# A change to a kernel

A Trainium2 kernel in raw Bass. Each change is traced through the code before it is run; then its result is given, and at the end why.

## The inputs

From the reference program:

~~~python
kernel_name = 'mk_adaln_ffn_d2_seqx_r8_1f5007'
~~~

The reference program's inputs, by name, type and shape:

~~~text
x: float32 [64, 32, 512]
cond_128: float32 [64, 128]
fside_S_0: float32 [32]
L0_cond_weight: float32 [32, 8, 9]
L0_cond_c_weight: float32 [32, 128]
L0_ffn_weight: float32 [512, 512]
L1_cond_W0: float32 [128, 128]
L1_cond_b0: float32 [128]
L1_cond_W1: float32 [128, 128]
L1_cond_b1: float32 [128]
L1_cond_W2: float32 [128, 8]
L1_cond_b2: float32 [8]
L1_cond_weight: float32 [8, 32, 32, 1]
L1_cond_bias_k: float32 [8, 32]
L1_ffn_kernel: bool [512, 512]
L1_ffn_scale: float32 []
~~~

## The kernel

This version passes the check below. Parts that the changes do not touch are left out, as marked.

~~~python
from contextlib import ExitStack
import concourse.bass as bass
from concourse import mybir
P = 128
F32 = mybir.dt.float32
F32R = mybir.dt.float32r
F16 = mybir.dt.float16
U8 = mybir.dt.uint8
ALU = mybir.AluOpType
ACT = mybir.ActivationFunctionType
AX_X = mybir.AxisListType.X
QMAX = 127.0
HALF_BIAS = 1536.0
ROUND = 1.5 * 2.0 ** 23 + 0x6600
TINY = 1.2e-38
def adaln_ffn(nc, x, cond, fside, conv_w, cond_w, ffn0_w, w0, b0, w1, b1, w2, b2, mix_w, mix_b,
              ffn1_w, ffn1_scale, out):
    B, C, L = x.shape
    D = cond.shape[1]
    _, CG, TAPS = conv_w.shape
    G = C // CG
    NK = w2.shape[1]
    NB = P // C
    NT = B // NB
    LC = L // P
    PAD = TAPS // 2
    SH = 2
    MS = (TAPS + 1) // SH
    CH = C // 2
    GH = G // 2
    NR = P // (CH * SH)
    HL = L // SH
    XW = L + 2 * PAD
    OL = P // C
    OH = C // OL
    NQ = B * C // 512
    NX = 2
    NX1 = 6
    NH = 3
    WARM = (9, 8)
    assert D == P and CH * SH == C and NR == 4 and MS * SH == TAPS + 1 and NT == 16 and NQ == 4
    x_rows = x.rearrange("b c l -> (b c) l")
    out_rows = out.rearrange("b c l -> (b c) l")
    with ExitStack() as ctx:
        def sb(name, shape, dt=F32):
            return ctx.enter_context(nc.sbuf_tensor(name, shape, dt))
        def sem(name):
            return ctx.enter_context(nc.semaphore(name))
        ident = sb("ident", [P, P])
# ... lines 50 to 56 left out
        fold = sb("fold", [C, CH])
# ... lines 58 to 61 left out
        conv_spread = sb("conv_spread", [C, SH, MS, G, CG, SH])
# ... lines 63 to 66 left out
        cond_raw = sb("cond_raw", [B, D])
        cond_w_raw = sb("cond_w_raw", [C, D])
        cond_T = sb("cond_T", [D, B])
        cond_wT = sb("cond_wT", [D, C, SH])
        q_raw = sb("q_raw", [P, LC, L])
# ... lines 72 to 75 left out
        w_scale = sb("w_scale", [P, L])
# ... lines 77 to 79 left out
        w0_sb = sb("w0_sb", [D, P])
        w1_sb = sb("w1_sb", [P, P])
        w2_sb = sb("w2_sb", [P, NK])
        b0_col = sb("b0_col", [P, 1])
        b1_col = sb("b1_col", [P, 1])
# ... lines 85 to 91 left out
        aggb = sb("aggb", [B, 2, C], F32R)
        aggb_row = sb("aggb_row", [2, B * C], F32R)
# ... lines 94 to 113 left out
        z_lo = sb("z_lo", [P, NH, L], F32R)
        res = sb("res", [P, 4, L])
        ps = ctx.enter_context(nc.psum_tensor("ps", [P, 8, 512], F32))
        Y = [ps[:, r, :] for r in range(NR)]
        TURN, ACC, Z, FIN = ps[:, 4, :], ps[:, 5, :], ps[:, 6, :], ps[:, 7, :]
        SMALL = Z
        QTURN = [ACC, TURN, FIN, ACC]
        WSC = ps[:, 2:4, 256:512]
        warm_set = sem("warm_set"); pads_set = sem("pads_set"); consts_set = sem("consts_set")
        ident_part = sem("ident_part"); ident_ready = sem("ident_ready"); ident_h_ready = sem("ident_h_ready")
        mask_part = sem("mask_part"); mask_ready = sem("mask_ready"); fold_ready = sem("fold_ready"); gelu_table = sem("gelu_table")
        rowm_part = sem("rowm_part"); rowm_ready = sem("rowm_ready"); low_high_ready = sem("low_high_ready")
        mix_zeroed = sem("mix_zeroed"); sign_ready = sem("sign_ready"); spread_zeroed = sem("spread_zeroed")
        cond_in = sem("cond_in"); cond_w_in = sem("cond_w_in"); conv_in = sem("conv_in"); fside_in = sem("fside_in")
        q_in = [sem(f"q_in{a}") for a in range(LC)]
        sign_in = sem("sign_in"); scale_in = sem("scale_in")
        w0_in = sem("w0_in"); b0_in = sem("b0_in"); w1_in = sem("w1_in"); b1_in = sem("b1_in")
        w2_in = sem("w2_in"); b2_in = sem("b2_in"); mixk_in = sem("mixk_in"); mixb_in = sem("mixb_in")
        cond_turned = sem("cond_turned"); cond_copied = sem("cond_copied")
# ... lines 133 to 141 left out
        wq_ready = sem("wq_ready"); wsc_mm = sem("wsc_mm"); wsc_ready = sem("wsc_ready")
        x_in = [[[sem(f"x_in{s}{q}{h}") for h in range(2)] for q in range(2)] for s in range(NX)]
        xr_in = [sem(f"xr_in{s}") for s in range(4)]
        stored = [sem(f"stored{s}") for s in range(4)]
        conv_done = sem("conv_done"); y_ready = sem("y_ready"); max_done = sem("max_done")
        swap_done = sem("swap_done"); both_done = sem("both_done"); cscale_done = sem("cscale_done")
        cinv_done = sem("cinv_done"); nscale_done = sem("nscale_done"); nhigh_done = sem("nhigh_done")
        ascale_done = sem("ascale_done"); quant_done = sem("quant_done"); turn_done = sem("turn_done")
# ... lines 150 to 152 left out
        res_ready = sem("res_ready")
        def need(eng, s, value):
            if value > 0:
                eng.wait_ge(s, value)
        def slot(t):
            return t // 4 % NX
        def mix_block(b, ol):
            return mix[C * b:C * (b + 1), :, C * b + ol:C * (b + 1):OL]
        def agg_block(b, ol, src=FIN):
            return src[C * ol:C * (ol + 1), :].rearrange("p (o t b) -> p b t o", o=OH, b=NB)[:, b]
        def load_shift(eng, t, s):
            q, h = t // 2 % 2, t % 2
            eng.dma_start(xs[64 * h + s:64 * (h + 1):SH, slot(t), q, :, PAD - s:PAD - s + L],
                          x[NB * t:NB * (t + 1)].rearrange("b c l -> c b l")).then_inc(x_in[slot(t)][q][h], 16)
        block = ctx.enter_context(nc.Block())
        @block.sync
        def _(sp):
            def load_x(t, s):
                need(sp, conv_done, t // 2 - 2 * NX + 1)
                load_shift(sp, t, s)
            def load_rows(t):
                need(sp, x1_ready, t - 3)
                sp.dma_start(xr[:, t % 4, :], x_rows[P * t:P * (t + 1), :]).then_inc(xr_in[t % 4], 16)
            def store(t):
                sp.wait_ge(res_ready, t + 1)
                sp.dma_start(out_rows[P * t:P * (t + 1), :], res[:, t % 4, :]).then_inc(stored[t % 4], 16)
            sp.dma_start(conv_raw[:], conv_w).then_inc(conv_in, 16)
            sp.wait_ge(pads_set, 2)
            load_x(0, 0)
            load_x(0, 1)
            for a in range(LC):
                if a == 0:
                    sp.wait_ge(x_in[0][0][0], 32)
                if a == 2:
                    sp.wait_ge(x_in[0][0][1], 32)
                sp.dma_start(q_raw[:, a, :], ffn0_w[P * a:P * (a + 1), :]).then_inc(q_in[a], 16)
            sp.wait_ge(q_in[0], 16)
            load_x(2, 0)
            sp.wait_ge(q_in[1], 16)
            load_x(2, 1)
            sp.wait_ge(q_in[2], 16)
            load_x(3, 0)
            sp.wait_ge(q_in[3], 16)
            load_x(3, 1)
            sp.wait_ge(x_in[0][1][0], 32)
            load_rows(0)
            sp.dma_start(sign_raw[:], ffn1_w.rearrange("(a p) f -> p a f", p=P)).then_inc(sign_in, 16)
            sp.wait_ge(x_in[0][1][1], 32)
            load_rows(1)
            sp.dma_start(scale_col[:], ffn1_scale.partition_broadcast(P)).then_inc(scale_in, 16)
            sp.wait_ge(xr_in[0], 16)
            load_x(4, 0)
            sp.wait_ge(sign_in, 16)
            load_x(4, 1)
            sp.wait_ge(xr_in[1], 16)
            load_x(5, 0)
            load_x(5, 1)
            sp.wait_ge(x_in[1][0][0], 32)
            load_rows(2)
            load_rows(3)
            sp.wait_ge(x_in[1][0][1], 32)
            load_x(6, 0)
            sp.wait_ge(xr_in[2], 16)
            load_x(6, 1)
            sp.wait_ge(xr_in[3], 16)
            load_x(7, 0)
            load_x(7, 1)
            for t in range(4, NT + 5):
                if t + 4 < NT:
                    load_x(t + 4, 0)
                    load_x(t + 4, 1)
                if t < NT:
                    load_rows(t)
                if 0 <= t - 5 < NT:
                    store(t - 5)
            for s in range(4):
                sp.wait_ge(stored[s], 16 * (NT // 4))
        @block.tensor
        def _(pe):
            def warm(n, out):
                for _ in range(n):
                    pe.matmul(out, ones_h[:, 0:P], ones_h[:, 0:out.shape[-1]], start=True, stop=True)
            def hidden1():
                pe.wait_ge(w0_in, 16)
                pe.matmul(SMALL[:, 0:B], w0_sb[:], cond_T[:, 0:B], start=True, stop=True).then_inc(h_mm, 1)
            def hidden2():
                pe.wait_ge(h_ready, 1)
                pe.wait_ge(w1_in, 16)
                pe.matmul(SMALL[:, B:2 * B], w1_sb[:], hid[:, 0, :], start=True, stop=True).then_inc(h_mm, 1)
            def logits():
                pe.wait_ge(h_ready, 2)
                pe.wait_ge(w2_in, 16)
                pe.matmul(SMALL[0:B, 2 * B:2 * B + NK], hid[:, 1, :], w2_sb[:], start=True, stop=True)\
                  .then_inc(logits_mm, 1)
            def ffn0_weights(a):
                pe.wait_ge(q_rounded, a + 1)
                need(pe, wq_ready, a - 2)
                for ih in range(2):
                    for p in range(2):
                        first = 4 * P * ih + 2 * p
                        mm = pe.transpose(QTURN[a].bitcast(F16)[:, P * (2 * ih + p):P * (2 * ih + p + 1)],
                                          q_round[:, a, :].bitcast(F16)[:, first:first + 4 * P - 3:4], ident_h[:])
                mm.then_inc(q_turned, 1)
            def ffn0_scales():
                pe.wait_ge(q_scales, 2)
                for a in range(LC):
                    mm = pe.matmul(WSC[:, a // 2, P * (a % 2):P * (a % 2 + 1)],
                                   q_max[:, 1, a:a + 1].to_broadcast([P, P]), ident[:],
                                   start=True, stop=True)
                mm.then_inc(wsc_mm, 1)
            def attention():
                pe.wait_ge(att_ready, 1)
                pe.transpose(SMALL[0:NK, 3 * B:4 * B], att[:, 2, :], ident[0:B, 0:B]).then_inc(att_turned, 1)
            def mixing_weights():
                pe.wait_ge(att_copied, 1)
                pe.wait_ge(mixk_in, 16)
                pe.wait_ge(mixb_in, 16)
                pe.matmul(SMALL[0:B, 4 * B:4 * B + C], att_T[:], mixb[:], start=True, stop=True).then_inc(aggb_mm, 1)
                for h in range(OH):
                    mm = pe.matmul(FIN[:, B * h:B * (h + 1)],
                                   mixk[:, OL * h:OL * (h + 1), :].rearrange("k o c -> k (o c)"), att_T[:],
                                   start=True, stop=True)
                mm.then_inc(agg_mm, 1)
            def spread_bias(n, last_turn):
                pe.wait_ge(aggb_rows, 32)
                pe.wait_ge(consts_set, 3)
                if n == 0:
                    pe.wait_ge(agg_copied, 2)
                else:
                    pe.wait_ge(xq_ready, last_turn + 1)
                pe.matmul(FIN if n == 0 else TURN, ones_r[:], aggb_row[:, 512 * n:512 * (n + 1)], start=True, stop=True).then_inc(bc_mm, 1)
            def conv_inputs(n, qs):
                for q in qs:
                    for h in range(2):
                        pe.wait_ge(x_in[n % NX][q][h], 32 * (n // NX + 1))
                need(pe, y_ready, 2 * (4 * n + 2 * qs[0]))
            def conv_step(n, qs, m):
                for r in range(NR):
                    for j in range(NB):
                        mm = pe.matmul(Y[r][C * j:C * (j + 1), HL * qs[0]:HL * (qs[-1] + 1)],
                                       conv_st[C * r:C * (r + 1), m].rearrange("k o p -> k (o p)"),
                                       xs[C * r:C * (r + 1), n % NX, qs[0]:qs[-1] + 1, j, SH * m:SH * m + L - 1:SH],
                                       start=(m == 0), stop=(m == MS - 1), tile_position=(C * r, C * j))
                return mm
            def conv(n, qs):
                conv_inputs(n, qs)
                for m in range(MS):
                    mm = conv_step(n, qs, m)
                mm.then_inc(conv_done, 1)
            def turn_tile(t):
                pe.wait_ge(quant_done, t + 1)
                need(pe, xq_ready, t)
                if t in (4, 5, 6):
                    pe.wait_ge(bc_copied, t - 2)
                for g in range(2):
                    for ih in range(2):
                        first = 2 * P * ih
                        turned = TURN[:, 2 * P * ih:2 * P * (ih + 1)].rearrange("i (p j g o) -> i g p j o", p=SH, j=NB, g=2)
                        mm = pe.matmul(turned[:, g], rounded[:, t % 4, g, :].bitcast(F16)[:, first:first + 2 * P:2],
                                       ident_p[:], start=True, stop=True)
                mm.then_inc(turn_done, 1)
            def ffn0_tile(t):
                pe.wait_ge(xq_ready, t + 1)
                need(pe, delta_ready, t)
                for c in range(LC):
                    mm = pe.matmul(ACC, xq[:, t % 2, P * c:P * (c + 1)], wq[:, c, :], start=(c == 0), stop=(c == LC - 1))
                mm.then_inc(ffn0_done, 1)
            def mix_tile(t):
                pe.wait_ge(x1_ready, t + 1)
                need(pe, z_ready, t)
                for c in range(LC):
                    mm = pe.matmul(Z[:, P * c:P * (c + 1)], x1[:, t % NX1, P * c:P * (c + 1)], mix[:, t, :],
                                   start=True, stop=True)
                mm.then_inc(mix_done, 1)
            def ffn1_tile(t):
                pe.wait_ge(hi_ready, t + 1)
                need(pe, res_ready, t)
                for c in range(LC):
                    pe.matmul(FIN, z_hi[:, t % NH, P * c:P * (c + 1)], sign[:, c, :], start=(c == 0), stop=False)
                pe.wait_ge(lo_ready, t + 1)
                for c in range(LC):
                    mm = pe.matmul(FIN, z_lo[:, t % NH, P * c:P * (c + 1)], sign[:, c, :], start=False,
                                   stop=(c == LC - 1))
                mm.then_inc(ffn1_done, 1)
            pe.wait_ge(warm_set, 1)
            warm(WARM[0], ACC)
            pe.wait_ge(fold_ready, 1)
            pe.wait_ge(spread_ready, SH * SH)
            for p in range(SH):
                for m in range(MS):
                    at = CH * (MS * p + m)
                    mm = pe.matmul(FIN[0:2 * C, at:at + CH], conv_spread[:, p, m].rearrange("o g c s -> o (g c s)"), fold[:],
                                   start=True, stop=True)
            mm.then_inc(conv_turned, 1)
            pe.wait_ge(ident_ready, 1)
            pe.wait_ge(cond_in, 16)
            pe.wait_ge(cond_w_in, 16)
            pe.transpose(TURN[:, 0:B], cond_raw[:], ident[0:B, 0:B])
            pe.transpose(TURN[:, B:B + C], cond_w_raw[:], ident[0:C, 0:C]).then_inc(cond_turned, 1)
            warm(WARM[1], ACC)
            pe.wait_ge(conv_copied, 2)
            conv_inputs(0, [0])
            conv_step(0, [0], 0)
            pe.wait_ge(cond_copied, 2)
            hidden1()
            conv_step(0, [0], 1)
            pe.wait_ge(fside_copied, 1)
            for g in range(2):
                for j in range(NB):
                    pe.matmul(FIN[C * j:C * (j + 1), 256 + NT * g:256 + NT * (g + 1)],
                              cond_wT[:, CH * g:CH * (g + 1)].rearrange("d o p -> d (o p)"),
                              cond_T[:, j:B:NB], start=True, stop=False, tile_position=(0, C * j))
                for j in range(NB):
                    mm = pe.matmul(FIN[C * j:C * (j + 1), 256 + NT * g:256 + NT * (g + 1)],
                                   fside_rep[:, CH * g:CH * (g + 1)].rearrange("a o p -> a (o p)"),
                                   ones[0:1, 0:NT], start=False, stop=True, tile_position=(0, C * j))
            mm.then_inc(ctx_ready, 1)
            conv_step(0, [0], 2)
            hidden2()
            conv_step(0, [0], 3)
            conv_step(0, [0], 4).then_inc(conv_done, 1)
            logits()
            pe.wait_ge(ident_h_ready, 2)
            ffn0_weights(0)
            ffn0_weights(1)
            pe.wait_ge(bias_copied, 1)
            ffn0_weights(2)
            ffn0_weights(3)
            attention()
            pe.wait_ge(y_ready, 4)
            ffn0_scales()
            pe.wait_ge(wq_ready, 3)
            mixing_weights()
            pe.wait_ge(wsc_ready, 1)
            conv_inputs(0, [1])
            for m in range(MS - 2):
                conv_step(0, [1], m)
            pe.wait_ge(wq_ready, LC)
            turn_tile(0)
            conv_step(0, [1], MS - 2)
            conv_step(0, [1], MS - 1).then_inc(conv_done, 1)
            ffn0_tile(0)
            turn_tile(1)
            ffn0_tile(1)
            pe.wait_ge(agg_copied, 2)
            pe.wait_ge(agg_spread, NB)
            spread_bias(0, 1)
            mix_tile(0)
            pe.wait_ge(bc_copied, 1)
            pe.wait_ge(sign_ready, 1)
            for t in range(4, NT + 5):
# ... lines 404 to 416 left out
        def _(dve):
            dve.memset(xs[:].rearrange("p n q b w -> p (n q b) w")[:, :, 0:PAD], 0.0).then_inc(pads_set, 1)
            dve.memset(xs[:].rearrange("p n q b w -> p (n q b) w")[:, :, PAD + L - 1:XW], 0.0).then_inc(pads_set, 1)
            dve.memset(ones_h[:], 1.0).then_inc(warm_set, 1)
            dve.memset(conv_spread[:].rearrange("o p m g c s -> o (p m g c s)"), 0.0).then_inc(spread_zeroed, 1)
            dve.memset(ones[:], 1.0).then_inc(consts_set, 1)
            dve.memset(ones_r[:].bitcast(F32), 1.0).then_inc(consts_set, 1)
            dve.memset(half_col[:], -HALF_BIAS).then_inc(consts_set, 1)
            def conv_weights():
                dve.wait_ge(ident_ready, 1)
                dve.tensor_tensor(fold[:], ident[0:C, 0:CH], ident[0:C, CH:C], ALU.add).then_inc(fold_ready, 1)
                dve.wait_ge(mask_ready, 1)
                dve.wait_ge(conv_in, 16)
                dve.wait_ge(spread_zeroed, 1)
                for p in range(SH):
                    for s in range(SH):
                        ms = [m for m in range(MS) if 0 <= SH * m + s - p < TAPS]
                        first = SH * ms[0] + s - p
                        taps = conv_raw[:, :, first:first + SH * len(ms) - 1:SH].rearrange("o c m -> o m c")
                        own = group_mask[:].unsqueeze(1).unsqueeze(3).to_broadcast([C, len(ms), G, CG])
                        dve.tensor_tensor(conv_spread[:, p, ms[0]:ms[-1] + 1, :, :, s],
                                          taps.unsqueeze(2).to_broadcast([C, len(ms), G, CG]), own, ALU.mult)\
                           .then_inc(spread_ready, 1)
            def conv_copy():
                dve.wait_ge(conv_turned, 1)
                for h in range(2):
                    dve.tensor_copy(conv_st[64 * h:64 * (h + 1)],
                                    FIN[0:2 * C, 0:SH * MS * CH].rearrange("k (p m o) -> k m o p", p=SH, m=MS))\
                       .then_inc(conv_copied, 1)
            def conv_bias():
                dve.wait_ge(ctx_ready, 1)
                dve.tensor_copy(bias_col[:], FIN[:, 256:256 + 2 * NT].rearrange("r (g t) -> r g t", g=2)).then_inc(bias_copied, 1)
            def ffn0_maximum(a):
                dve.wait_ge(q_in[a], 16)
                dve.tensor_reduce(q_max[:, 0, a:a + 1], q_raw[:, a, :], AX_X, ALU.max, apply_absolute_value=True)\
                   .then_inc(q_maxima, 1)
            def ffn0_inverses(h):
                a = slice(2 * h, 2 * h + 2)
                dve.wait_ge(q_maxima, 2 * h + 2)
                dve.tensor_scalar(q_max[:, 2, a], q_max[:, 0, a], 1.0 / QMAX, TINY, ALU.mult, ALU.max).then_inc(q_floored, 1)
                dve.tensor_scalar(q_max[:, 1, a], q_max[:, 0, a], 1.0 / QMAX, None, ALU.mult).then_inc(q_scales, 1)
                dve.wait_ge(q_floored, h + 1)
                dve.reciprocal(q_inv[:, a], q_max[:, 2, a]).then_inc(q_inverted, 1)
            def ffn0_scales():
                dve.wait_ge(wsc_mm, 1)
                dve.tensor_copy(w_scale[:].rearrange("p (h f) -> p h f", h=2), WSC).then_inc(wsc_ready, 1)
            def softmax_first():
                dve.wait_ge(logits_mm, 1)
                dve.wait_ge(b2_in, 16)
                dve.tensor_tensor(att[:, 0, :], SMALL[0:B, 2 * B:2 * B + NK], b2_rows[:], ALU.add).then_inc(soft_step, 1)
                dve.wait_ge(soft_step, 1)
                dve.tensor_reduce(att_s[:, 0:1], att[:, 0, :], AX_X, ALU.max).then_inc(soft_step, 1)
                dve.wait_ge(soft_step, 2)
                dve.tensor_scalar(att_s[:, 1:2], att_s[:, 0:1], -1.0, None, ALU.mult).then_inc(soft_step, 1)
            def softmax_second():
                dve.wait_ge(exp_ready, 1)
                dve.reciprocal(att_s[:, 3:4], att_s[:, 2:3]).then_inc(soft_step, 1)
                dve.wait_ge(soft_step, 4)
                dve.tensor_scalar(att[:, 2, :], att[:, 1, :], att_s[:, 3:4], None, ALU.mult).then_inc(att_ready, 1)
            def attention_copy():
                dve.wait_ge(att_turned, 1)
                dve.tensor_copy(att_T[:], SMALL[0:NK, 3 * B:4 * B]).then_inc(att_copied, 1)
            def mixed_bias():
                dve.wait_ge(aggb_mm, 1)
                dve.tensor_copy(aggb[:, 0, :], SMALL[0:B, 4 * B:4 * B + C]).then_inc(aggb_hi, 1)
                dve.wait_ge(aggb_hi, 1)
                dve.tensor_tensor(aggb[:, 1, :], SMALL[0:B, 4 * B:4 * B + C], aggb[:, 0, :].bitcast(F32), ALU.subtract)\
                   .then_inc(aggb_lo, 1)
            def mixing_weights():
                dve.wait_ge(mix_zeroed, 1)
                dve.wait_ge(agg_mm, 1)
                for ol in range(2, OL):
                    for b in range(NB):
                        last = dve.tensor_copy(mix_block(b, ol), agg_block(b, ol))
                last.then_inc(agg_copied, 1)
            def maxima(t):
                q, h = t // 2 % 2, t % 2
                dve.wait_ge(y_ready, 2 * t + 2)
                need(dve, quant_done, t - 3)
                dve.tensor_reduce(row_max[:, q, h, :], ysb[:, t % 4], AX_X, ALU.max, apply_absolute_value=True)\
                   .then_inc(max_done, 1)
            def scales(t, n):
                q, hs = t // 2 % 2, slice(t % 2, t % 2 + n)
                flat = lambda a: a[:, q, hs, :].rearrange("r h g -> r (h g)")
                done = t + n
                dve.wait_ge(max_done, done)
                dve.stream_shuffle(flat(row_swap), flat(row_max), [i ^ 1 for i in range(32)]).then_inc(swap_done, n)
                dve.wait_ge(swap_done, done)
                dve.scalar_tensor_tensor(out=flat(row_both), in0=flat(row_max), scalar=QMAX * TINY, in1=flat(row_swap),
                                         op0=ALU.max, op1=ALU.max).then_inc(both_done, n)
                dve.wait_ge(both_done, done)
                dve.tensor_scalar(flat(c_scale), flat(row_both), 1.0 / QMAX, None, ALU.mult).then_inc(cscale_done, n)
                dve.wait_ge(cscale_done, done)
                dve.reciprocal(flat(c_inv), flat(c_scale)).then_inc(cinv_done, n)
                dve.stream_shuffle(flat(n_scale), flat(c_scale), [2 * (i % 16) for i in range(32)]).then_inc(nscale_done, n)
                dve.wait_ge(nscale_done, done)
                dve.tensor_scalar(n_high[:, q, hs], n_scale[:, q, hs, 1], low_high[:, 1:2], None, ALU.mult)\
                   .then_inc(nhigh_done, n)
                dve.wait_ge(nhigh_done, done)
                dve.scalar_tensor_tensor(out=a_scale[:, t:t + n], in0=n_scale[:, q, hs, 0], scalar=low_high[:, 0:1],
                                         in1=n_high[:, q, hs], op0=ALU.mult, op1=ALU.add).then_inc(ascale_done, n)
            def dequantise(t):
                dve.wait_ge(ffn0_done, t + 1)
                dve.wait_ge(ascale_done, t + 1)
                need(dve, x1_ready, t - 1)
                dve.scalar_tensor_tensor(out=delta[:, t % 2, :], in0=ACC, scalar=a_scale[:, t:t + 1],
                                         in1=w_scale[:], op0=ALU.mult, op1=ALU.mult).then_inc(delta_ready, 1)
            def mix_bias(t):
                dve.wait_ge(mix_done, t + 1)
                dve.wait_ge(bc_copied, t // 4 + 1)
                need(dve, hi_ready, t - 1)
                need(dve, lo_ready, t - 1)
                dve.tensor_tensor(z[:, t % 2, :].rearrange("p (c r) -> p c r", c=LC),
                                  Z.rearrange("p (c r) -> p c r", c=LC),
                                  aggb_bc[:, t:t + 1, :].to_broadcast([P, LC, P]), ALU.add).then_inc(z_ready, 1)
            def result(t):
                dve.wait_ge(ffn1_done, t + 1)
                need(dve, stored[t % 4], 16 * (t // 4))
                dve.scalar_tensor_tensor(out=res[:, t % 4, :], in0=FIN, scalar=scale_col[:, 0:1],
                                         in1=x1[:, t % NX1, :], op0=ALU.mult, op1=ALU.add).then_inc(res_ready, 1)
            conv_weights()
            conv_copy()
            dve.wait_ge(cond_turned, 1)
            dve.tensor_copy(cond_T[:], TURN[:, 0:B]).then_inc(cond_copied, 1)
            dve.tensor_copy(cond_wT[:], TURN[:, B:B + C].unsqueeze(2).to_broadcast([D, C, SH])).then_inc(cond_copied, 1)
            dve.wait_ge(fside_in, 16)
            dve.tensor_copy(fside_rep[:], fside_row[:].unsqueeze(2).to_broadcast([1, C, SH])).then_inc(fside_copied, 1)
            dve.wait_ge(rowm_ready, 1)
            dve.tensor_reduce(low_high[:], row_mask[:].rearrange("r (k h) -> r h k", h=2), AX_X, ALU.add)\
               .then_inc(low_high_ready, 1)
            dve.wait_ge(low_high_ready, 1)
            ffn0_maximum(0)
            ffn0_maximum(1)
            ffn0_inverses(0)
            conv_bias()
            ffn0_maximum(2)
            ffn0_maximum(3)
            ffn0_inverses(1)
            softmax_first()
            maxima(0)
            softmax_second()
            maxima(1)
            attention_copy()
            scales(0, 2)
            ffn0_scales()
            mixed_bias()
            mixing_weights()
            dequantise(0)
            maxima(2)
            dequantise(1)
            maxima(3)
            scales(2, 2)
            dve.wait_ge(scale_in, 16)
            for t in range(4, NT + 5):
# ... lines 571 to 579 left out
                    maxima(t + 1)
                if 2 <= t - 2 < NT:
                    dequantise(t - 2)
        @block.scalar
        def _(act):
            act.dma_start(cond_raw[:], cond).then_inc(cond_in, 16)
            act.dma_start(cond_w_raw[:], cond_w).then_inc(cond_w_in, 16)
            act.wait_ge(pads_set, 2)
            load_shift(act, 1, 0)
            load_shift(act, 1, 1)
            act.dma_start(w0_sb[:], w0).then_inc(w0_in, 16)
            act.dma_start(b0_col[:], b0.rearrange("(c a) -> c a", a=1)).then_inc(b0_in, 16)
            act.dma_start(w1_sb[:], w1).then_inc(w1_in, 16)
            act.dma_start(b1_col[:], b1.rearrange("(c a) -> c a", a=1)).then_inc(b1_in, 16)
            act.wait_ge(consts_set, 3)
            act.activation(table_col[:, 0:1], half_col[:], ACT.Gelu).then_inc(gelu_table, 1)
            def hidden(n, bias_in, bias):
                act.wait_ge(h_mm, n + 1)
                act.wait_ge(bias_in, 16)
                act.activation(hid[:, n, :], SMALL[:, B * n:B * (n + 1)], ACT.Gelu, bias=bias).then_inc(h_ready, 1)
            def ffn0_weights(a):
                act.wait_ge(q_turned, a + 1)
                act.activation(wq[:, :, P * a:P * (a + 1)],
                               QTURN[a].bitcast(F16)[:, 0:L].rearrange("p (c f) -> p c f", c=LC),
                               ACT.Identity, bias=half_col[:, 0:1]).then_inc(wq_ready, 1)
            def exponentials():
                act.wait_ge(soft_step, 3)
                act.activation(att[:, 1, :], att[:, 0, :], ACT.Exp, bias=att_s[:, 1:2],
                               accum_out=att_s[:, 2:3]).then_inc(exp_ready, 1)
            def mixing_weights():
                act.wait_ge(mix_zeroed, 1)
                act.wait_ge(agg_mm, 1)
                act.activation(agg_sb[:], FIN[0:C], ACT.Copy).then_inc(agg_in, 1)
                for b in range(NB):
                    last = act.activation(mix_block(b, 1), agg_block(b, 1), ACT.Copy)
                last.then_inc(agg_copied, 1)
            def spread_bias(n):
                act.wait_ge(bc_mm, n + 1)
                act.activation(aggb_bc[:, 4 * n:4 * (n + 1), :].rearrange("p t r -> p (t r)"), FIN if n == 0 else TURN, ACT.Copy)\
                   .then_inc(bc_copied, 1)
            def convolved(t, g):
                act.wait_ge(conv_done, t // 2 + 1)
                act.wait_ge(bias_copied, 1)
                need(act, quant_done, t - 3)
                act.activation(ysb[:, t % 4, g, :], Y[2 * (t % 2) + g][:, HL * (t // 2 % 2):HL * (t // 2 % 2 + 1)],
                               ACT.Identity, bias=bias_col[:, g, t:t + 1]).then_inc(y_ready, 1)
            def quantised(t):
                act.wait_ge(turn_done, t + 1)
                need(act, ffn0_done, t - 1)
                act.activation(xq[:, t % 2, :], TURN, ACT.Identity, bias=half_col[:, 0:1])\
                   .then_inc(xq_ready, 1)
            def high_part(t):
                act.wait_ge(z_ready, t + 1)
                need(act, ffn1_done, t - NH + 1)
                act.activation(z_hi[:, t % NH, :], z[:, t % 2, :], ACT.Copy).then_inc(hi_ready, 1)
            hidden(0, b0_in, b0_col[:, 0:1])
            hidden(1, b1_in, b1_col[:, 0:1])
            act.activation(table_col[:, 1:2], half_col[:], ACT.Exp).then_inc(exp_table, 1)
            convolved(0, 0)
            convolved(0, 1)
            exponentials()
            convolved(1, 0)
            convolved(1, 1)
            ffn0_weights(0)
            ffn0_weights(1)
            ffn0_weights(2)
            ffn0_weights(3)
# ... lines 647 to 671 left out
        def _(pool):
            nc.gpsimd.memset(ident[:], 0.0).then_inc(ident_part, 1)
            pool.wait_ge(ident_part, 1)
            nc.gpsimd.affine_select(out=ident[:], in_=ident[:], compare_op=ALU.not_equal, fill=1.0, base=0,
                                    pattern=[[-1, P]], channel_multiplier=1).then_inc(ident_ready, 1)
            nc.gpsimd.memset(group_mask[:], 1.0).then_inc(mask_part, 1)
            pool.wait_ge(mask_part, 1)
            nc.gpsimd.affine_select(out=group_mask[:], in_=group_mask[:], compare_op=ALU.is_ge, fill=0.0, base=0,
                                    pattern=[[-CG, G]], channel_multiplier=1).then_inc(mask_part, 1)
            pool.wait_ge(mask_part, 2)
            nc.gpsimd.affine_select(out=group_mask[:], in_=group_mask[:], compare_op=ALU.is_ge, fill=0.0,
                                    base=CG - 1, pattern=[[CG, G]], channel_multiplier=-1).then_inc(mask_ready, 1)
            pool.dma_start(fside_row[:], fside.rearrange("(a c) -> a c", a=1)).then_inc(fside_in, 16)
            pool.dma_start(w2_sb[:], w2).then_inc(w2_in, 16)
            pool.dma_start(b2_rows[:], b2.partition_broadcast(B)).then_inc(b2_in, 16)
            pool.dma_start(mixk[:], mix_w).then_inc(mixk_in, 16)
            pool.dma_start(mixb[:], mix_b).then_inc(mixb_in, 16)
            pool.wait_ge(ident_ready, 1)
            nc.gpsimd.tensor_copy(ident_h[:], ident[:]).then_inc(ident_h_ready, 1)
            nc.gpsimd.tensor_copy(ident_p[:].rearrange("k (p o) -> k p o", p=SH), ident[:].rearrange("k (o p) -> k p o", p=SH))\
              .then_inc(ident_h_ready, 1)
            nc.gpsimd.memset(row_mask[:], 1.0).then_inc(rowm_part, 1)
            pool.wait_ge(rowm_part, 1)
            nc.gpsimd.affine_select(out=row_mask[:], in_=row_mask[:], compare_op=ALU.is_ge, fill=0.0, base=0,
                                    pattern=[[-CH, 2 * NR]], channel_multiplier=1).then_inc(rowm_part, 1)
            pool.wait_ge(rowm_part, 2)
            nc.gpsimd.affine_select(out=row_mask[:], in_=row_mask[:], compare_op=ALU.is_ge, fill=0.0,
                                    base=CH - 1, pattern=[[CH, 2 * NR]], channel_multiplier=-1).then_inc(rowm_ready, 1)
            nc.gpsimd.memset(mix[:], 0.0).then_inc(mix_zeroed, 1)
            for a in range(LC):
                pool.wait_ge(q_inverted, a // 2 + 1)
                nc.gpsimd.tensor_scalar(q_round[:, a, :], q_raw[:, a, :], q_inv[:, a:a + 1], ROUND, ALU.mult, ALU.add)\
                  .then_inc(q_rounded, 1)
            def quantise(t):
                q, h = t // 2 % 2, t % 2
                pool.wait_ge(cinv_done, t + 1)
                pool.wait_ge(y_ready, 2 * t + 2)
                need(pool, turn_done, t - 3)
                for g in range(2):
                    last = nc.gpsimd.tensor_scalar(rounded[:, t % 4, g, :], ysb[:, t % 4, g, :], c_inv[:, q, h, g:g + 1], ROUND,
                                                   ALU.mult, ALU.add)
                last.then_inc(quant_done, 1)
            def first_sum(t):
                pool.wait_ge(delta_ready, t + 1)
                pool.wait_ge(xr_in[t % 4], 16 * (t // 4 + 1))
                need(pool, res_ready, t - NX1 + 1)
                nc.gpsimd.tensor_tensor(x1[:, t % NX1, :], xr[:, t % 4, :], delta[:, t % 2, :], ALU.add)\
                  .then_inc(x1_ready, 1)
            def low_part(t):
                pool.wait_ge(hi_ready, t + 1)
                need(pool, ffn1_done, t - NH + 1)
                nc.gpsimd.tensor_tensor(z_lo[:, t % NH, :], z[:, t % 2, :], z_hi[:, t % NH, :].bitcast(F32), ALU.subtract)\
                  .then_inc(lo_ready, 1)
            quantise(0)
            quantise(1)
            pool.wait_ge(mix_zeroed, 1)
            pool.wait_ge(agg_in, 1)
            pool.wait_ge(quant_done, 2)
            for b in range(NB):
                need(pool, agg_spread, b)
                nc.gpsimd.tensor_copy(mix_block(b, 0), agg_block(b, 0, agg_sb)).then_inc(agg_spread, 1)
            pool.wait_ge(agg_spread, NB)
            pool.wait_ge(aggb_lo, 1)
            for h in range(2):
                pool.dma_start(aggb_row[h:h + 1, :].bitcast(F32).rearrange("a (b o) -> a b o", b=B),
                               aggb[:, h, :].bitcast(F32)).then_inc(aggb_rows, 16)
            pool.wait_ge(sign_in, 16)
            nc.gpsimd.tensor_scalar(sign[:], sign_raw[:], 2.0, -1.0, ALU.mult, ALU.add).then_inc(sign_ready, 1)
            first_sum(0)
            first_sum(1)
            quantise(2)
            quantise(3)
# ... lines 744 to 751 left out
_INS = ['x', 'cond_128', 'fside_S_0', 'L0_cond_weight', 'L0_cond_c_weight', 'L0_ffn_weight', 'L1_cond_W0',
        'L1_cond_b0', 'L1_cond_W1', 'L1_cond_b1', 'L1_cond_W2', 'L1_cond_b2', 'L1_cond_weight',
        'L1_cond_bias_k', 'L1_ffn_kernel', 'L1_ffn_scale']
def kernel(**inputs):
# ... lines 756 to 761 left out
    for name in _INS:
# ... lines 763 to 768 left out
        args.append(nc.dram_tensor(f"in_{name}_dram", a.shape, _mybir.dt.from_np(a.dtype), kind="ExternalInput").ap())
    out = nc.dram_tensor("out_0_dram", arrays["in_x_dram"].shape, _mybir.dt.float32, kind="ExternalOutput").ap()
# ... lines 771 to 774 left out
~~~

## The check

Each version is built for the chip and then run in the instruction-level simulator with its race detector on. The run must end, and the outputs must be finite and agree with the reference within bounds. A version can fail by a data race, a semaphore race, a deadlock, NaN or inf, wrong values, a read of memory that it has not written, or a refusal by the build. The simulator fills memory that was never written with NaN and refuses most reads of bytes that still belong to an earlier tile.

## Change 1, to the kernel above

~~~diff
--- before.py
+++ after.py
@@ -37,7 +37,7 @@
     NX = 2
     NX1 = 6
     NH = 3
-    WARM = (9, 8)
+    WARM = (7, 2, 4, 4)
     assert D == P and CH * SH == C and NR == 4 and MS * SH == TAPS + 1 and NT == 16 and NQ == 4
     x_rows = x.rearrange("b c l -> (b c) l")
     out_rows = out.rearrange("b c l -> (b c) l")
@@ -117,8 +117,8 @@
         Y = [ps[:, r, :] for r in range(NR)]
         TURN, ACC, Z, FIN = ps[:, 4, :], ps[:, 5, :], ps[:, 6, :], ps[:, 7, :]
         SMALL = Z
-        QTURN = [ACC, TURN, FIN, ACC]
-        WSC = ps[:, 2:4, 256:512]
+        QTURN = [ACC, TURN, ACC, TURN]
+        WSC = Z
         warm_set = sem("warm_set"); pads_set = sem("pads_set"); consts_set = sem("consts_set")
         ident_part = sem("ident_part"); ident_ready = sem("ident_ready"); ident_h_ready = sem("ident_h_ready")
         mask_part = sem("mask_part"); mask_ready = sem("mask_ready"); fold_ready = sem("fold_ready"); gelu_table = sem("gelu_table")
@@ -176,45 +176,47 @@
             def store(t):
                 sp.wait_ge(res_ready, t + 1)
                 sp.dma_start(out_rows[P * t:P * (t + 1), :], res[:, t % 4, :]).then_inc(stored[t % 4], 16)
+            def load_q(a):
+                sp.dma_start(q_raw[:, a, :], ffn0_w[P * a:P * (a + 1), :]).then_inc(q_in[a], 16)
             sp.dma_start(conv_raw[:], conv_w).then_inc(conv_in, 16)
+            sp.dma_start(w1_sb[:], w1).then_inc(w1_in, 16)
+            sp.dma_start(cond_w_raw[:], cond_w).then_inc(cond_w_in, 16)
             sp.wait_ge(pads_set, 2)
             load_x(0, 0)
             load_x(0, 1)
-            for a in range(LC):
-                if a == 0:
-                    sp.wait_ge(x_in[0][0][0], 32)
-                if a == 2:
-                    sp.wait_ge(x_in[0][0][1], 32)
-                sp.dma_start(q_raw[:, a, :], ffn0_w[P * a:P * (a + 1), :]).then_inc(q_in[a], 16)
+            load_q(0)
+            sp.wait_ge(x_in[0][0][0], 32)
+            load_q(1)
+            load_q(2)
+            sp.wait_ge(x_in[0][0][1], 32)
+            load_q(3)
+            load_x(2, 0)
             sp.wait_ge(q_in[0], 16)
-            load_x(2, 0)
+            load_x(2, 1)
             sp.wait_ge(q_in[1], 16)
-            load_x(2, 1)
+            load_x(3, 0)
             sp.wait_ge(q_in[2], 16)
-            load_x(3, 0)
+            load_x(3, 1)
             sp.wait_ge(q_in[3], 16)
-            load_x(3, 1)
-            sp.wait_ge(x_in[0][1][0], 32)
             load_rows(0)
             sp.dma_start(sign_raw[:], ffn1_w.rearrange("(a p) f -> p a f", p=P)).then_inc(sign_in, 16)
-            sp.wait_ge(x_in[0][1][1], 32)
+            sp.wait_ge(x_in[0][1][0], 32)
             load_rows(1)
             sp.dma_start(scale_col[:], ffn1_scale.partition_broadcast(P)).then_inc(scale_in, 16)
+            load_x(4, 0)
+            sp.wait_ge(x_in[0][1][1], 32)
+            load_x(4, 1)
+            load_x(5, 0)
             sp.wait_ge(xr_in[0], 16)
-            load_x(4, 0)
+            load_x(5, 1)
             sp.wait_ge(sign_in, 16)
-            load_x(4, 1)
+            load_rows(2)
             sp.wait_ge(xr_in[1], 16)
-            load_x(5, 0)
-            load_x(5, 1)
+            load_rows(3)
             sp.wait_ge(x_in[1][0][0], 32)
-            load_rows(2)
-            load_rows(3)
+            load_x(6, 0)
+            load_x(6, 1)
             sp.wait_ge(x_in[1][0][1], 32)
-            load_x(6, 0)
-            sp.wait_ge(xr_in[2], 16)
-            load_x(6, 1)
-            sp.wait_ge(xr_in[3], 16)
             load_x(7, 0)
             load_x(7, 1)
             for t in range(4, NT + 5):
@@ -246,7 +248,7 @@
                   .then_inc(logits_mm, 1)
             def ffn0_weights(a):
                 pe.wait_ge(q_rounded, a + 1)
-                need(pe, wq_ready, a - 2)
+                need(pe, wq_ready, a - 1)
                 for ih in range(2):
                     for p in range(2):
                         first = 4 * P * ih + 2 * p
@@ -255,8 +257,9 @@
                 mm.then_inc(q_turned, 1)
             def ffn0_scales():
                 pe.wait_ge(q_scales, 2)
+                pe.wait_ge(aggb_lo, 1)
                 for a in range(LC):
-                    mm = pe.matmul(WSC[:, a // 2, P * (a % 2):P * (a % 2 + 1)],
+                    mm = pe.matmul(WSC[:, P * a:P * (a + 1)],
                                    q_max[:, 1, a:a + 1].to_broadcast([P, P]), ident[:],
                                    start=True, stop=True)
                 mm.then_inc(wsc_mm, 1)
@@ -335,27 +338,25 @@
                                    stop=(c == LC - 1))
                 mm.then_inc(ffn1_done, 1)
             pe.wait_ge(warm_set, 1)
-            warm(WARM[0], ACC)
+            warm(WARM[0], Y[0])
+            pe.wait_ge(ident_ready, 1)
+            pe.wait_ge(cond_in, 16)
+            pe.transpose(TURN[:, 0:B], cond_raw[:], ident[0:B, 0:B]).then_inc(cond_turned, 1)
             pe.wait_ge(fold_ready, 1)
             pe.wait_ge(spread_ready, SH * SH)
             for p in range(SH):
                 for m in range(MS):
                     at = CH * (MS * p + m)
-                    mm = pe.matmul(FIN[0:2 * C, at:at + CH], conv_spread[:, p, m].rearrange("o g c s -> o (g c s)"), fold[:],
+                    mm = pe.matmul(ACC[0:2 * C, at:at + CH], conv_spread[:, p, m].rearrange("o g c s -> o (g c s)"), fold[:],
                                    start=True, stop=True)
             mm.then_inc(conv_turned, 1)
-            pe.wait_ge(ident_ready, 1)
-            pe.wait_ge(cond_in, 16)
+            pe.wait_ge(cond_copied, 1)
+            hidden1()
             pe.wait_ge(cond_w_in, 16)
-            pe.transpose(TURN[:, 0:B], cond_raw[:], ident[0:B, 0:B])
             pe.transpose(TURN[:, B:B + C], cond_w_raw[:], ident[0:C, 0:C]).then_inc(cond_turned, 1)
-            warm(WARM[1], ACC)
-            pe.wait_ge(conv_copied, 2)
-            conv_inputs(0, [0])
-            conv_step(0, [0], 0)
+            warm(WARM[1], Y[0])
+            hidden2()
             pe.wait_ge(cond_copied, 2)
-            hidden1()
-            conv_step(0, [0], 1)
             pe.wait_ge(fside_copied, 1)
             for g in range(2):
                 for j in range(NB):
@@ -367,33 +368,36 @@
                                    fside_rep[:, CH * g:CH * (g + 1)].rearrange("a o p -> a (o p)"),
                                    ones[0:1, 0:NT], start=False, stop=True, tile_position=(0, C * j))
             mm.then_inc(ctx_ready, 1)
-            conv_step(0, [0], 2)
-            hidden2()
-            conv_step(0, [0], 3)
-            conv_step(0, [0], 4).then_inc(conv_done, 1)
             logits()
+            warm(WARM[2], Y[0])
+            pe.wait_ge(conv_copied, 2)
+            conv_inputs(0, [0])
+            for m in range(MS - 2):
+                conv_step(0, [0], m)
+            attention()
+            conv_step(0, [0], MS - 2)
+            conv_step(0, [0], MS - 1).then_inc(conv_done, 1)
             pe.wait_ge(ident_h_ready, 2)
             ffn0_weights(0)
             ffn0_weights(1)
             pe.wait_ge(bias_copied, 1)
+            warm(WARM[3], FIN)
+            mixing_weights()
             ffn0_weights(2)
+            conv_inputs(0, [1])
+            conv_step(0, [1], 0)
             ffn0_weights(3)
-            attention()
-            pe.wait_ge(y_ready, 4)
+            conv_step(0, [1], 1)
             ffn0_scales()
-            pe.wait_ge(wq_ready, 3)
-            mixing_weights()
-            pe.wait_ge(wsc_ready, 1)
-            conv_inputs(0, [1])
-            for m in range(MS - 2):
-                conv_step(0, [1], m)
+            conv_step(0, [1], 2)
             pe.wait_ge(wq_ready, LC)
             turn_tile(0)
-            conv_step(0, [1], MS - 2)
-            conv_step(0, [1], MS - 1).then_inc(conv_done, 1)
+            conv_step(0, [1], 3)
             ffn0_tile(0)
+            conv_step(0, [1], 4).then_inc(conv_done, 1)
             turn_tile(1)
             ffn0_tile(1)
+            pe.wait_ge(wsc_ready, 1)
             pe.wait_ge(agg_copied, 2)
             pe.wait_ge(agg_spread, NB)
             spread_bias(0, 1)
@@ -441,7 +445,7 @@
                 dve.wait_ge(conv_turned, 1)
                 for h in range(2):
                     dve.tensor_copy(conv_st[64 * h:64 * (h + 1)],
-                                    FIN[0:2 * C, 0:SH * MS * CH].rearrange("k (p m o) -> k m o p", p=SH, m=MS))\
+                                    ACC[0:2 * C, 0:SH * MS * CH].rearrange("k (p m o) -> k m o p", p=SH, m=MS))\
                        .then_inc(conv_copied, 1)
             def conv_bias():
                 dve.wait_ge(ctx_ready, 1)
@@ -459,7 +463,7 @@
                 dve.reciprocal(q_inv[:, a], q_max[:, 2, a]).then_inc(q_inverted, 1)
             def ffn0_scales():
                 dve.wait_ge(wsc_mm, 1)
-                dve.tensor_copy(w_scale[:].rearrange("p (h f) -> p h f", h=2), WSC).then_inc(wsc_ready, 1)
+                dve.tensor_copy(w_scale[:], WSC).then_inc(wsc_ready, 1)
             def softmax_first():
                 dve.wait_ge(logits_mm, 1)
                 dve.wait_ge(b2_in, 16)
@@ -535,9 +539,10 @@
                 dve.scalar_tensor_tensor(out=res[:, t % 4, :], in0=FIN, scalar=scale_col[:, 0:1],
                                          in1=x1[:, t % NX1, :], op0=ALU.mult, op1=ALU.add).then_inc(res_ready, 1)
             conv_weights()
-            conv_copy()
             dve.wait_ge(cond_turned, 1)
             dve.tensor_copy(cond_T[:], TURN[:, 0:B]).then_inc(cond_copied, 1)
+            conv_copy()
+            dve.wait_ge(cond_turned, 2)
             dve.tensor_copy(cond_wT[:], TURN[:, B:B + C].unsqueeze(2).to_broadcast([D, C, SH])).then_inc(cond_copied, 1)
             dve.wait_ge(fside_in, 16)
             dve.tensor_copy(fside_rep[:], fside_row[:].unsqueeze(2).to_broadcast([1, C, SH])).then_inc(fside_copied, 1)
@@ -545,21 +550,21 @@
             dve.tensor_reduce(low_high[:], row_mask[:].rearrange("r (k h) -> r h k", h=2), AX_X, ALU.add)\
                .then_inc(low_high_ready, 1)
             dve.wait_ge(low_high_ready, 1)
+            conv_bias()
+            softmax_first()
             ffn0_maximum(0)
+            softmax_second()
             ffn0_maximum(1)
             ffn0_inverses(0)
-            conv_bias()
+            attention_copy()
             ffn0_maximum(2)
             ffn0_maximum(3)
             ffn0_inverses(1)
-            softmax_first()
             maxima(0)
-            softmax_second()
+            mixed_bias()
             maxima(1)
-            attention_copy()
             scales(0, 2)
             ffn0_scales()
-            mixed_bias()
             mixing_weights()
             dequantise(0)
             maxima(2)
@@ -583,14 +588,10 @@
         @block.scalar
         def _(act):
             act.dma_start(cond_raw[:], cond).then_inc(cond_in, 16)
-            act.dma_start(cond_w_raw[:], cond_w).then_inc(cond_w_in, 16)
+            act.dma_start(w0_sb[:], w0).then_inc(w0_in, 16)
             act.wait_ge(pads_set, 2)
             load_shift(act, 1, 0)
             load_shift(act, 1, 1)
-            act.dma_start(w0_sb[:], w0).then_inc(w0_in, 16)
-            act.dma_start(b0_col[:], b0.rearrange("(c a) -> c a", a=1)).then_inc(b0_in, 16)
-            act.dma_start(w1_sb[:], w1).then_inc(w1_in, 16)
-            act.dma_start(b1_col[:], b1.rearrange("(c a) -> c a", a=1)).then_inc(b1_in, 16)
             act.wait_ge(consts_set, 3)
             act.activation(table_col[:, 0:1], half_col[:], ACT.Gelu).then_inc(gelu_table, 1)
             def hidden(n, bias_in, bias):
@@ -635,9 +636,9 @@
             hidden(0, b0_in, b0_col[:, 0:1])
             hidden(1, b1_in, b1_col[:, 0:1])
             act.activation(table_col[:, 1:2], half_col[:], ACT.Exp).then_inc(exp_table, 1)
+            exponentials()
             convolved(0, 0)
             convolved(0, 1)
-            exponentials()
             convolved(1, 0)
             convolved(1, 1)
             ffn0_weights(0)
@@ -681,6 +682,8 @@
             pool.wait_ge(mask_part, 2)
             nc.gpsimd.affine_select(out=group_mask[:], in_=group_mask[:], compare_op=ALU.is_ge, fill=0.0,
                                     base=CG - 1, pattern=[[CG, G]], channel_multiplier=-1).then_inc(mask_ready, 1)
+            pool.dma_start(b0_col[:], b0.rearrange("(c a) -> c a", a=1)).then_inc(b0_in, 16)
+            pool.dma_start(b1_col[:], b1.rearrange("(c a) -> c a", a=1)).then_inc(b1_in, 16)
             pool.dma_start(fside_row[:], fside.rearrange("(a c) -> a c", a=1)).then_inc(fside_in, 16)
             pool.dma_start(w2_sb[:], w2).then_inc(w2_in, 16)
             pool.dma_start(b2_rows[:], b2.partition_broadcast(B)).then_inc(b2_in, 16)
@@ -722,6 +725,10 @@
                 need(pool, ffn1_done, t - NH + 1)
                 nc.gpsimd.tensor_tensor(z_lo[:, t % NH, :], z[:, t % 2, :], z_hi[:, t % NH, :].bitcast(F32), ALU.subtract)\
                   .then_inc(lo_ready, 1)
+            pool.wait_ge(aggb_lo, 1)
+            for h in range(2):
+                pool.dma_start(aggb_row[h:h + 1, :].bitcast(F32).rearrange("a (b o) -> a b o", b=B),
+                               aggb[:, h, :].bitcast(F32)).then_inc(aggb_rows, 16)
             quantise(0)
             quantise(1)
             pool.wait_ge(mix_zeroed, 1)
@@ -731,10 +738,6 @@
                 need(pool, agg_spread, b)
                 nc.gpsimd.tensor_copy(mix_block(b, 0), agg_block(b, 0, agg_sb)).then_inc(agg_spread, 1)
             pool.wait_ge(agg_spread, NB)
-            pool.wait_ge(aggb_lo, 1)
-            for h in range(2):
-                pool.dma_start(aggb_row[h:h + 1, :].bitcast(F32).rearrange("a (b o) -> a b o", b=B),
-                               aggb[:, h, :].bitcast(F32)).then_inc(aggb_rows, 16)
             pool.wait_ge(sign_in, 16)
             nc.gpsimd.tensor_scalar(sign[:], sign_raw[:], 2.0, -1.0, ALU.mult, ALU.add).then_inc(sign_ready, 1)
             first_sum(0)
~~~

### Trace

1. Hunks in order.
   - WARM becomes four counts.
   - QTURN becomes ACC, TURN, ACC, TURN (banks 5, 4, 5, 4). WSC moves from halves of banks 2 and 3 to Z (bank 6, 512 columns).
   - SP queue: loads are reordered; w1 and cond_w move here.
   - PE `ffn0_weights`: wait is `a - 1` instead of `a - 2`. PE `ffn0_scales`: adds `aggb_lo`, flat WSC index.
   - PE prologue: conv weights turn into ACC, warm-ups go to Y[0] and FIN, cond is turned in two steps, attention and mixing move earlier, `wait_ge(wsc_ready, 1)` moves from before `conv_inputs(0, [1])` to after `ffn0_tile(1)`.
   - DVE: `conv_copy` reads ACC, `ffn0_scales` copies flat, order changes.
   - ACT: w0 stays, other loads leave, `exponentials` moves ahead of `convolved`.
   - Pool: b0 and b1 loads arrive; the `aggb_row` DMAs move before `quantise(0)`.

2. Sizes. `CH * SH == C`, `NR == 4` and `NT == 16` give C=32, CH=16, NB=4, B=64. `LC = L // P` and the four-entry use give L=512, LC=4, HL=256. `conv_step(0, [0], 4)` as the last step gives MS=5. SMALL columns in bank 6: hidden 0:128, logits from 128, attention 192:256, aggb 256:288.

3. SP queue. Could a dropped wait let a load overwrite live data? `load_x(4..7)` fill slot 1 for the first time, with `need(sp, conv_done, ...)` non-positive. `load_rows(0..3)` fill four distinct slots. `load_rows(6)` still needs `x1_ready` 3, so the first round of `xr_in[2]` has been consumed. The removed waits were pacing only. `load_x(0,0)` and `load_x(0,1)` share one semaphore, but consumers wait for the full 32.

4. TURN in the prologue. PE writes columns 0:64, `cond_turned` 1. DVE copies and raises `cond_copied` to 1. PE executes `pe.wait_ge(cond_copied, 1)` before the second transpose into 64:96, so bank 4 has no overlap. DVE then waits `cond_turned` 2, PE waits `cond_copied` 2 before `ffn0_weights(1)` writes TURN.

5. ACC in the prologue. The conv turn fills 160 columns of 64 partitions; `conv_copy` reads them. The next ACC write is `ffn0_weights(0)`, behind `pe.wait_ge(conv_copied, 2)`. For a=2 the wait is `wq_ready` 1 (ACC consumed), for a=3 it is 2 (TURN consumed). Both match the new two-bank alternation.

6. FIN and Y. `warm(WARM[3], FIN)` follows `bias_copied` 1, so the context read has ended; `mixing_weights` then writes FIN on the same engine. `warm(..., Y[0])` precedes the first conv step, which has `start=True` at m=0. Half q=1 of Y is started after `need(pe, y_ready, 4)`, so ACT has finished reading q=0 before the bank's bits are cleared. Interleaved groups between conv steps go to banks 4, 5 and 6, so no group in Y loses its bits.

7. Z as WSC. All earlier readers must be done: ACT hidden reads (`h_ready` 2 seen in `logits`), softmax, attention copy and both mixed-bias reads, all covered by `pe.wait_ge(aggb_lo, 1)` with DVE's order. The four matmuls cover columns 0:512. `mix_tile(0)` next writes Z, behind `pe.wait_ge(wsc_ready, 1)`. Bank 6 is guarded.

8. Deadlock walk. PE `attention` needs `att_ready`, which needs `exp_ready`; ACT now runs `exponentials` before `convolved(0, 0)`, which needs `conv_done` 1 issued after attention. No cycle. DVE softmax follows `logits_mm`, issued before the conv. PE `mixing_weights` needs `att_copied`, whose `att_turned` came earlier. DVE `maxima(0)` needs `y_ready` 2, produced before ACT's weights. `mixed_bias` needs `aggb_mm`, issued after `ffn0_weights(1)`, whose `q_rounded` 2 needs only `q_inverted` 1. Pool waits `aggb_lo` before `quantise(0)`; DVE reaches it with no quantise dependence. `conv_done` 2 now comes after `ffn0_tile(0)`, so it needs `xq_ready` 1. ACT's lines 647 to 671 are left out, so whether `quantised(0)` precedes `convolved(2, ...)` there is not visible.

9. The moved `wsc_ready` wait. Who reads `w_scale`? `dequantise` on DVE: `in1=w_scale[:]`. The writer is also DVE: `dve.tensor_copy(w_scale[:], WSC).then_inc(wsc_ready, 1)`. Is the copy's completion ordered before the first read? `dequantise(0)` waits `ffn0_done` 1 and `ascale_done` 1; its third wait has value -1 and vanishes. `ascale_done` was raised in `scales(0, 2)`, before the copy.

10. That leaves `ffn0_done` 1. Before the change PE waited `wsc_ready` 1 ahead of the second conv, so `ffn0_tile(0)` came after the completed copy and `ffn0_done` carried that order back to DVE. Now PE runs `ffn0_scales()` (which raises `wsc_mm`), conv steps, `turn_tile(0)`, `ffn0_tile(0)`, `turn_tile(1)`, `ffn0_tile(1)`, and only then waits `wsc_ready`. The inputs of `ffn0_tile(0)` are `wq_ready` 4 and `xq_ready` 1, the latter from `turn_done` 1, `quant_done` 1, `cinv_done` 1, all with DVE sources ahead of the copy.

11. Does anything between copy and read supply the order? DVE `mixing_weights` waits `mix_zeroed` and `agg_mm`, both independent of the copy. Its six tensor copies signal `agg_copied`, which DVE does not wait on. Queue order remains. The Trainium skill's VectorE page says that a same-engine read-after-write is not made safe by the drain and that the vendor's compiler wants a semaphore; it also measured that one intervening DVE op removes the stale read, so the bytes would probably be right. For a race detector built on semaphores, though, the pair is unordered. The kernel waits on its own engine's semaphores for such pairs even across intervening work: `dve.wait_ge(spread_zeroed, 1)` after three more memsets, `pool.wait_ge(ident_ready, 1)` after several operations, and `ascale_done` in `dequantise` itself. This one pair has lost its wait.

12. Later trips. `dequantise(1)` waits `ffn0_done` 2; `ffn0_tile(1)` needed `delta_ready` 1, a DVE instruction after the copy. So only t=0 is exposed.

13. Remaining places. The `aggb_row` DMAs still follow `aggb_lo`, and `spread_bias` waits `aggb_rows` 32. b0, b1, w0, w1 and cond_w keep one load per semaphore and their waits of 16. The flat copy and matmul operands keep legal shapes: one bank, fp32.

14. Weighing. Banks and the visible waits close. The single open pair is the `w_scale` write against the `dequantise(0)` read, on every schedule, since no semaphore path joins them in the printed code. The unseen ACT order is a lesser risk of deadlock. The forecast is a data race on `w_scale`; it would pass only if the detector accepts DVE queue order.

Verdict before the run: it fails with a data race (chance of passing: 14 in 100).

### Result

The version failed with a data race.

~~~text
RaceCondition: Single-core race (core 0)
READ(w_scale) without proper synchronization with prior op WRITE(w_scale) which is DVE instruction #47, but this READ is only synchronized with DVE instructions through #46.
Prior Instruction I-1527 : DVE TensorCopy wait:S[wsc_mm]>=1 out=[dt.float32@w_scale_set:[[512, 128], [1, 512]]] in=[dt.float32@ps_set+3072:[[4096, 128], [1, 512]]]  update:S[wsc_ready]++1
Current Instruction I-1540 : DVE TensorScalarPtr wait:S[ascale_done]>=1 out=[dt.float16@delta_set:[[1024, 128], [1, 512]]] in=[dt.float32@ps_set+2560:[[4096, 128], [1, 512]], dt.float32@a_scale_set:[[16, 128], [1, 1]], dt.float32@w_scale_set:[[512, 128], [1, 512]]] op0=AluOpType.mult reverse0=False op1=AluOpType.mult reverse1=False apply_transpose=False is_tensor_scalar_addr=False is_scalar_tensor_tensor=True is_tensor_tensor_scan=False negate_second_output=False  update:S[delta_ready]++1
~~~

## Trying a fix

Steps 9 to 11 found it: I-1527 is the `w_scale` copy, DVE instruction #47, and I-1540 is the read in `dequantise(0)`, synchronized only through #46. The repair can supply `wsc_ready` 1 on DVE; restoring PE's early wait would undo the change's overlap.

~~~diff
--- before.py
+++ after.py
@@ -567,4 +567,5 @@
             ffn0_scales()
             mixing_weights()
+            dve.wait_ge(wsc_ready, 1)
             dequantise(0)
             maxima(2)
~~~

The wait follows the copy in DVE's queue, and `wsc_ready` rises when that copy completes, so the read becomes ordered and no cycle forms. The counts stay unchanged, and later calls inherit the order. The failing run reached I-1540, behind `ffn0_done` 1, so `xq_ready` 1 was raised without `conv_done` 2 and step 8's deadlock worry is gone. What remains is a later race hidden by this one, likely only around left-out lines. Chance of passing: 89 in 100.

The patched version passed the check.

The run confirms that `dve.wait_ge(wsc_ready, 1)` is enough for the check; the patched version was not run on a chip. It cures the fault by ordering the read after the completed copy, and keeps every line of the change. It gives up only an overlap of `dequantise(0)` with an unfinished copy. The forecast's "likely only around left-out lines" was a guess; no later race was reported.

## Why change 1 failed

The rule is that on one engine's queue such as DVE's, too, a semaphore path or an explicit drain must come between a write and its later read. The detector does not count DVE queue order alone as synchronization: a wait on `ascale_done` covered the DVE instructions through #46, and the copy is #47. Before the change, PE's `pe.wait_ge(wsc_ready, 1)` stood ahead of `ffn0_tile(0)`, so `ffn0_done` carried the copy's completion back to DVE.

On a chip harm is unlikely: the Trainium skill's VectorE page says the drain does not make a same-engine read-after-write safe, but that one intervening DVE operation removed the stale reads it measured. Eight copies of `mixing_weights` intervene here. This case was not run on a chip.

The trace in hindsight. The forecast before the first run was right, and by the true cause. Steps 9 and 10 decided it.

Step 11 is false in "Its six tensor copies": `range(2, OL)` with OL=4 gives 2 values, times NB=4, so eight, and by `last.then_inc(agg_copied, 1)` only the last of them signals `agg_copied`.

Step 1 is false in "w0 stays, other loads leave": on ACT the `cond_raw` load and both `load_shift` calls stay as well; cond_w, b0, w1 and b1 leave.

Step 8 left a doubt resting on the omitted ACT lines, a possible deadlock over `conv_done` 2 and `xq_ready` 1. The patched version keeps that order and ran to the end, which settles it for the simulator. Step 14's doubt whether the detector accepts queue order was settled by the failing run.

To carry over. When a wait on another engine is moved later, list the pairs it ordered indirectly, including a write and a read on one engine such as DVE, and check that a semaphore path still joins each.
